# A change to a kernel

A Trainium2 kernel in raw Bass. Each change is traced through the code before it is run; then its result is given, and at the end why.

## The inputs

From the reference program:

~~~python
kernel_name = 'mk_xattn_ffn_d1_seqx_r4_36ae3f'
~~~

The reference program's inputs, by name, type and shape:

~~~text
x: float32 [4, 512, 512]
ctx_512: float32 [4, 512, 128]
L0_xattn_W0: float32 [8, 128, 64]
L0_xattn_a_self0: float32 [8, 64]
L0_xattn_a_neigh0: float32 [8, 64]
L0_xattn_b0: float32 [8, 64]
L0_xattn_W1: float32 [8, 512, 64]
L0_xattn_a_self1: float32 [8, 64]
L0_xattn_a_neigh1: float32 [8, 64]
L0_xattn_b1: float32 [8, 64]
L0_ffn_w_gating: float32 [2, 512, 2048]
L0_ffn_w_linear: float32 [2048, 512]
~~~

## The kernel

This version passes the check below. Parts that the changes do not touch are left out, as marked.

~~~python
from contextlib import ExitStack
import concourse.bass as bass
from concourse import mybir
P = 128
# ... lines 5 to 10 stand in the diff
LRELU_ALPHA = 0.2
MASK_VAL = -1e10
# ... lines 13 to 18 stand in the diff
    def add(self, k=1):
        self.n += k
        return self.base + self.n
def dense_program(nc, T):
    x, ctx_in, out = T["x"], T["ctx"], T["out"]
    B, N, D = x.shape
    FI = ctx_in.shape[2]
    H, _, O = T["W0"].shape
    HID = T["wg"].shape[2]
    NT = N // P
    KD = D // P
    HB = HID // P
    assert H * O == D and FI == P and N == 512 and D == 512
    with ExitStack() as st:
        def sb(name, shape, dt=F32):
            return st.enter_context(nc.sbuf_tensor("d_" + name, shape, dt))
        def ps(name, shape, dt=F32):
            return st.enter_context(nc.psum_tensor("d_" + name, shape, dt))
        def sem(name):
            return st.enter_context(nc.semaphore("d_" + name))
        ident = sb("ident", [P, P])
        ident_b = sb("ident_b", [P, P], BF16)
        ones8 = sb("ones8", [H, P])
        W = [sb("W0", [P, 1, D]), sb("W1", [P, KD, D])]
        a_self = sb("a_self", [P, 2, D])
        a_neigh = sb("a_neigh", [P, 2, D])
        bias = sb("bias", [P, 2, D])
        w_gating = sb("w_gating", [P, 2 * KD, HID], BF16)
        w_linear = sb("w_linear", [P, HB, D], BF16)
        x_t = sb("x_t", [P, NT, D])
        ctx_t = sb("ctx_t", [P, NT, FI])
        mask = sb("mask", [P, NT, N])
        in_T = sb("in_T", [P, KD, N])
        feat = sb("feat", [P, NT, D])
        attn_s = sb("attn_s", [P, NT, H])
        attn_n = sb("attn_n", [P, NT, H])
        attn_nT = sb("attn_nT", [H, N])
        attn_nT1 = sb("attn_nT1", [H, N])
        gat = sb("gat", [P, NT, D])
        work = sb("work", [P, NT, D])
        e1 = sb("e1", [P, N])
        e2 = sb("e2", [P, N])
        z = sb("z", [P, N])
        prob = sb("prob", [P, N])
        prob_T = sb("prob_T", [P, N])
        stat = sb("stat", [P, 8])
        bn6 = sb("bn6", [P, NT, 6])
        mv = sb("mv", [P, NT, 2])
        std = sb("std", [P, NT])
        rstd = sb("rstd", [P, NT])
        xq8 = sb("xq8", [P, NT, D], FP8)
        xqb = sb("xqb", [P, NT, D], BF16)
        x_T = sb("x_T", [P, KD, N], BF16)
        gate16 = sb("gate16", [P, N], BF16)
        gelu16 = sb("gelu16", [P, N], BF16)
        up16 = sb("up16", [P, N], BF16)
        act16 = sb("act16", [P, N], BF16)
        acts = sb("acts", [P, HB, N], BF16)
        y16 = sb("y16", [P, D], BF16)
        out_t = sb("out_t", [P, NT, D])
        ps_big = ps("ps_big", [P, 4, 512])
# ... lines 80 to 84 left out
        consts_loaded = sem("consts_loaded")
        ident_zero = sem("ident_zero")
        ident_ready = sem("ident_ready")
        w_staged = sem("w_staged")
        w_quant = sem("w_quant")
        inputs_loaded = sem("inputs_loaded")
        stored = sem("stored")
        vec = sem("vec")
        var_ready = sem("var_ready")
        std_ready = sem("std_ready")
        turned = sem("turned")
        turned_sb = sem("turned_sb")
        feat_ready = sem("feat_ready")
        feat_sb = sem("feat_sb")
        attn_ready = sem("attn_ready")
        attn_turned = sem("attn_turned")
        row_picked = sem("row_picked")
        row_spread = sem("row_spread")
        hvec = sem("hvec")
        max_ready = sem("max_ready")
        prob_ready = sem("prob_ready")
        prob_turned = sem("prob_turned")
        prob_T_ready = sem("prob_T_ready")
        agg_ready = sem("agg_ready")
        min_ready = sem("min_ready")
        exp_ready = sem("exp_ready")
        hidden_ready = sem("hidden_ready")
        xq_ready = sem("xq_ready")
        xq_turned = sem("xq_turned")
        x_T_ready = sem("x_T_ready")
        gate_ready = sem("gate_ready")
        gate16_ready = sem("gate16_ready")
        gelu_ready = sem("gelu_ready")
        acts_ready = sem("acts_ready")
        fvec = sem("fvec")
        down_ready = sem("down_ready")
        out_ready = sem("out_ready")
        STAGES = 2 * KD + HB // KD
        stage = work[:, :, :].rearrange("p a b -> p (a b)")
        q_c = feat[:, :, :].rearrange("p a b -> p (a b)")
        q_t = gat[:, :, :].rearrange("p a b -> p (a b)")
        wg_dram = T["wg"].rearrange("g (k p) n -> (g k) p n", p=P)
        wl_dram = T["wl"].rearrange("(c k p) n -> c p k n", p=P, k=KD)
        VEC_N, HVEC_N, FVEC_N = 31, 1 + 6 * NT, 6
        block = st.enter_context(nc.Block())
        @block.sync
        def _(sp):
            sp.dma_start(W[0][:, 0, :].rearrange("p (h o) -> p h o", h=H),
                         T["W0"].rearrange("h f o -> f h o")).then_inc(consts_loaded, 16)
            for k in range(KD):
                sp.dma_start(W[1][:, k, :].rearrange("p (h o) -> p h o", h=H),
                             T["W1"][:, k * P:(k + 1) * P, :].rearrange("h f o -> f h o")).then_inc(consts_loaded, 16)
            for l in range(2):
                for dst, name in ((a_self, "as"), (a_neigh, "an"), (bias, "b")):
                    row = T[f"{name}{l}"].rearrange("h o -> (h o)")
                    sp.dma_start(dst[:, l, :], row.partition_broadcast(P)).then_inc(consts_loaded, 16)
            with sp.Fori(0, 2 * KD) as c:
                sp.wait_ge(w_quant, c)
                sp.dma_start(stage, wg_dram[c]).then_inc(w_staged, 16)
            with sp.Fori(0, HB // KD) as c:
                sp.wait_ge(w_quant, c + 2 * KD)
                sp.dma_start(stage.rearrange("p (k n) -> p k n", k=KD), wl_dram[c]).then_inc(w_staged, 16)
            with sp.Fori(0, B) as b:
                sp.wait_ge(out_ready, b)
                sp.dma_start(x_t[:, :, :], x[b].rearrange("(t p) d -> p t d", p=P)).then_inc(inputs_loaded, 16)
                sp.dma_start(ctx_t[:, :, :], ctx_in[b].rearrange("(t p) d -> p t d", p=P)).then_inc(inputs_loaded, 16)
                sp.wait_ge(out_ready, b + 1)
                sp.dma_start(out[b].rearrange("(t p) d -> p t d", p=P), out_t[:, :, :]).then_inc(stored, 16)
            sp.wait_ge(stored, 16 * B)
        @block.gpsimd
        def _(pool):
            nc.gpsimd.memset(ones8[:, :], 1.0).then_inc(ident_zero, 1)
            nc.gpsimd.memset(ident[:, :], 0.0).then_inc(ident_zero, 1)
            pool.wait_ge(ident_zero, 2)
            nc.gpsimd.affine_select(out=ident[:, :], in_=ident[:, :], compare_op=ALU.not_equal, fill=1.0,
                                    base=0, pattern=[[-1, P]], channel_multiplier=1).then_inc(ident_ready, 1)
            pool.wait_ge(ident_ready, 1)
            nc.gpsimd.tensor_copy(ident_b[:, :], ident[:, :]).then_inc(ident_ready, 1)
# ... lines 163 to 229 left out
        def _(act):
            with act.Fori(0, B) as b:
                act.wait_ge(var_ready, b * 2 + 1)
                nc.scalar.activation(std[:, :], std[:, :], ACT.Sqrt).then_inc(std_ready, 1)
                for l in range(2):
                    for k in range(1 if l == 0 else KD):
                        act.wait_ge(turned, b * (1 + KD) + (k if l == 0 else 1 + k) + 1)
                        nc.scalar.copy(in_T[:, k, :], ps_T[:, :]).then_inc(turned_sb, 1)
                    act.wait_ge(feat_ready, b * 2 + l + 1)
                    for m in range(NT):
                        nc.scalar.copy(feat[:, m, :], ps_big[:, m, :]).then_inc(feat_sb, 1)
                    with act.Fori(0, H) as h:
                        for t in range(NT):
                            i = (b * (2 * H) + h + l * H) * NT + t
                            act.wait_ge(max_ready, i + 1)
                            nc.scalar.activation(prob[:, :], z[:, :], ACT.Exp, bias=stat[:, 0:1],
                                                 accum_out=stat[:, 1:2]).then_inc(prob_ready, 1)
                            act.wait_ge(prob_turned, i + 1)
                            nc.scalar.copy(prob_T[:, :], ps_pT[:, :]).then_inc(prob_T_ready, 1)
                    act.wait_ge(min_ready, b * 2 + l + 1)
                    nc.scalar.activation(work[:, :, :], work[:, :, :], ACT.Exp).then_inc(exp_ready, 1)
                act.wait_ge(var_ready, b * 2 + 2)
                nc.scalar.activation(std[:, :], std[:, :], ACT.Sqrt).then_inc(std_ready, 1)
                for c in range(KD // 2):
                    act.wait_ge(xq_turned, b * (KD // 2) + c + 1)
                    nc.scalar.copy(x_T[:, 2 * c:2 * c + 2, :],
                                   ps_Tb.rearrange("p (k n) -> p k n", k=2)).then_inc(x_T_ready, 1)
                with act.Fori(0, HB) as hb:
                    act.wait_ge(gate16_ready, b * HB + hb + 1)
                    nc.scalar.activation(gelu16[:, :], gate16[:, :], ACT.Gelu_apprx_tanh).then_inc(gelu_ready, 1)
        @block.vector
        def _(dve):
            V = nc.vector
# ... lines 263 to 268 left out
            wl = w_linear[:, :, :].rearrange("p a b -> p (a b)")
            for flat, first, n in ((wq, 0, 2 * KD), (wl, 2 * KD, HB // KD)):
                with dve.Fori(0, n) as c:
                    count = Count((c + first) * 3)
                    def step(ins):
                        ins.then_inc(vec, 1)
                        dve.wait_ge(vec, count.add())
                    dve.wait_ge(w_staged, (c + first + 1) * 16)
                    quantise(flat[:, bass.ds(c * HID, HID)], stage, q_c, q_t, step).then_inc(w_quant, 1)
            dve.wait_ge(w_quant, STAGES)
            dve.wait_ge(consts_loaded, 16 * (1 + KD + 6))
            dve.wait_ge(ident_ready, 2)
            with dve.Fori(0, B) as b:
                count = Count(b * VEC_N + 3 * STAGES)
                def step(ins):
                    ins.then_inc(vec, 1)
                    dve.wait_ge(vec, count.add())
                def spacer():
                    V.memset(stat[:, 7:8], 0.0)
                def moments(src, n):
                    for t in range(NT):
                        last = V.bn_stats(bn6[:, t, :], src[:, t, :])
                    step(last)
                    spacer()
                    for t in range(NT):
                        last = V.bn_aggr(mv[:, t, :], bn6[:, t, :])
                    step(last)
                    V.tensor_scalar(std[:, :], mv[:, :, 1], LN_EPS, None, ALU.add).then_inc(var_ready, 1)
                    dve.wait_ge(std_ready, b * 2 + n)
# ... lines 298 to 300 left out
                for t in range(NT):
                    last = V.tensor_scalar(work[:, t, :], x_t[:, t, :], mv[:, t, 0:1], rstd[:, t:t + 1],
# ... lines 303 to 306 left out
                for l in range(2):
                    dve.wait_ge(feat_sb, (b * 2 + l + 1) * NT)
                    for dst, a in ((attn_s, a_self), (attn_n, a_neigh)):
                        for m in range(NT):
                            last = V.tensor_tensor(work[:, m, :], feat[:, m, :], a[:, l, :], ALU.mult)
                        step(last)
                        for m in range(NT):
                            last = V.tensor_reduce(dst[:, m, :], work[:, m, :].rearrange("p (h o) -> p h o", h=H),
                                                   AX.X, ALU.add)
                        step(last)
                    V.tensor_copy(work[:, 0, 0:1], attn_n[:, 0, 0:1]).then_inc(attn_ready, 1)
                    dve.wait_ge(attn_turned, b * 2 + l + 1)
                    V.tensor_copy(attn_nT[:, :], ps_bc[0:H, :]).then_inc(vec, 1)
                    attn_nT_written = count.add()
                    with dve.Fori(0, H) as h:
                        j = b * (2 * H) + h + l * H
                        hcount = Count(j * HVEC_N)
                        def hstep(ins):
                            ins.then_inc(hvec, 1)
                            dve.wait_ge(hvec, hcount.add())
                        dve.wait_ge(vec, attn_nT_written)
                        V.tensor_scalar(attn_nT1[:, :], attn_nT[:, :], ident[0:H, bass.ds(h, 1)], None,
                                        ALU.mult).then_inc(row_picked, 1)
                        dve.wait_ge(row_spread, j + 1)
                        for t in range(NT):
                            i = j * NT + t
                            hstep(V.tensor_scalar(e1[:, :], ps_bc[:, :], attn_s[:, t, bass.ds(h, 1)], None, ALU.add))
                            hstep(V.scalar_tensor_tensor(out=e2[:, :], in0=e1[:, :], scalar=LRELU_ALPHA,
                                                         in1=e1[:, :], op0=ALU.mult, op1=ALU.max))
                            hstep(V.tensor_tensor(z[:, :], e2[:, :], mask[:, t, :], ALU.add))
                            hstep(V.tensor_reduce(stat[:, 2:3], z[:, :], AX.X, ALU.max))
                            V.tensor_scalar(stat[:, 0:1], stat[:, 2:3], -1.0, None, ALU.mult).then_inc(max_ready, 1)
                            dve.wait_ge(agg_ready, i + 1)
                            hstep(V.reciprocal(stat[:, 3:4], stat[:, 1:2]))
                            hstep(V.tensor_scalar(gat[:, t, bass.ds(h * O, O)], ps_agg[:, 0:O], stat[:, 3:4], None,
                                                  ALU.mult))
                        step_h = V.tensor_copy(stat[:, 4:5], stat[:, 3:4])
                        hstep(step_h)
                        assert hcount.n == HVEC_N
                    for t in range(NT):
                        last = V.tensor_tensor(gat[:, t, :], gat[:, t, :], bias[:, l, :], ALU.add)
                    step(last)
                    V.tensor_scalar(work[:, :, :], gat[:, :, :], 0.0, None, ALU.min).then_inc(min_ready, 1)
                    dve.wait_ge(exp_ready, b * 2 + l + 1)
                    last = V.scalar_tensor_tensor(out=gat[:, :, :], in0=work[:, :, :], scalar=-1.0, in1=gat[:, :, :],
                                                  op0=ALU.add, op1=ALU.max)
                    if l == 0:
                        last.then_inc(hidden_ready, 1)
                        dve.wait_ge(hidden_ready, b + 1)
                    else:
                        step(last)
                step(V.tensor_tensor(x_t[:, :, :], x_t[:, :, :], gat[:, :, :], ALU.add))
                moments(x_t, 2)
                spacer()
                for t in range(NT):
                    last = V.tensor_scalar(xq8[:, t, :], x_t[:, t, :], mv[:, t, 0:1], rstd[:, t:t + 1],
                                           ALU.subtract, ALU.mult, saturate=False)
                step(last)
                spacer()
                V.tensor_copy(xqb[:, :, :], xq8[:, :, :]).then_inc(xq_ready, 1)
                with dve.Fori(0, HB) as hb:
                    f = b * HB + hb
                    fcount = Count(f * FVEC_N)
                    def fstep(ins):
                        ins.then_inc(fvec, 1)
                        dve.wait_ge(fvec, fcount.add())
                    dve.wait_ge(gate_ready, b * HB + hb + 1)
                    V.tensor_copy(gate16[:, :], ps_big[:, 0, :]).then_inc(gate16_ready, 1)
                    fstep(V.tensor_copy(up16[:, :], ps_big[:, 1, :]))
                    dve.wait_ge(gelu_ready, f + 1)
                    fstep(V.tensor_tensor(act16[:, :], gelu16[:, :], up16[:, :], ALU.mult))
                    quantise(acts[:, bass.ds(hb, 1), :], act16[:, :], e1[:, :], e2[:, :], fstep).then_inc(acts_ready, 1)
                    fstep(V.tensor_copy(stat[:, 5:6], mv[:, 0, 0:1]))
                    assert fcount.n == FVEC_N
                dve.wait_ge(down_ready, b + 1)
                dve.wait_ge(stored, b * 16)
                for t in range(NT):
                    step(V.tensor_copy(y16[:, :], ps_big[:, t, :]))
                    ins = V.tensor_tensor(out_t[:, t, :], x_t[:, t, :], y16[:, :], ALU.add)
                    if t < NT - 1:
# ... lines 387 to 392 stand in the diff
def kernel(**inputs):
    import numpy as _np
    import concourse.bacc as _bacc
    from concourse import mybir as _mybir
    from concourse.bass_utils import run_bass_kernel_spmd as _run
    nc = _bacc.Bacc("TRN2", target_bir_lowering=False, num_devices=1)
    arrays, T = {}, {}
    for short, name in _INS.items():
        a = _np.ascontiguousarray(inputs[name])
# ... lines 402 to 407 stand in the diff
~~~

## The check

Each version is built for the chip and then run in the instruction-level simulator with its race detector on. The run must end, and the outputs must be finite and agree with the reference within bounds. A version can fail by a data race, a semaphore race, a deadlock, NaN or inf, wrong values, a read of memory that it has not written, or a refusal by the build. The simulator fills memory that was never written with NaN and refuses most reads of bytes that still belong to an earlier tile. The race detector takes semaphore waits and drains, with what follows from them, as order. Queue order serves between TensorE's matmuls and transposes, except in the row-tile case below; on another engine it does not order a compute instruction's write after an earlier compute instruction's read, whatever the distance. It also counts as data races, when nothing orders them, two engines on one PSUM bank and 32-partition quadrant, reads included; two matmuls from different row tiles of one tiling mode into one bank and quadrant; and two Pool instructions in which different Q7 cores both read or both write the same 16 partitions, the cores being counted from each operand's start partition. A wait on an engine's compute instruction covers its earlier compute instructions. Most reads of SBUF or PSUM bytes last written under another tensor's name are refused, padding included.

## Change 1, to the kernel above

~~~diff
--- before.py
+++ after.py
@@ -5,6 +5,10 @@
 F32 = mybir.dt.float32
 BF16 = mybir.dt.bfloat16
 FP8 = mybir.dt.float8e4
+U32 = mybir.dt.uint32
+I32 = mybir.dt.int32
+RADD = bass.bass_isa.ReduceOp.add
+RMAX = bass.bass_isa.ReduceOp.max
 ALU = mybir.AluOpType
 ACT = mybir.ActivationFunctionType
 AX = mybir.AxisListType
@@ -13,6 +17,7 @@
 LN_EPS = 1e-5
 E4M3_FLOOR = 1.5 * 2.0 ** -6
 E4M3_SHIFT = 2.0 ** 20
+ROUNDING = 10 * 2.0 ** -24 * -MASK_VAL
 class Count:
     def __init__(self, base):
         self.base, self.n = base, 0
@@ -387,6 +392,525 @@
                         step(ins)
                 ins.then_inc(out_ready, 1)
                 assert count.n == VEC_N
+def fast_program(nc, T, bad_flag):
+    x, ctx_in, out = T["x"], T["ctx"], T["out"]
+    B, N, D = x.shape
+    FI = ctx_in.shape[2]
+    H, _, O = T["W0"].shape
+    HID = T["wg"].shape[2]
+    NT, KD, HB = N // P, D // P, HID // P
+    NP = 2 * KD + HB // KD
+    RING = 3
+    DE = 4
+    with ExitStack() as st:
+        def sb(name, shape, dt=F32):
+            return st.enter_context(nc.sbuf_tensor("f_" + name, shape, dt))
+        def sem(name):
+            return st.enter_context(nc.semaphore("f_" + name))
+        ident = sb("ident", [P, P])
+        ident_b = sb("ident_b", [P, P], BF16)
+        ones = sb("ones", [P, 1])
+        x_t = sb("x_t", [P, B * NT, D])
+        top8 = sb("top8", [P, B * NT, 8])
+        at8 = sb("at8", [P, B * NT, 8], U32)
+        src1 = sb("src1", [P, B * NT], U32)
+        src2 = sb("src2", [P, B * NT], U32)
+        ctx_g = sb("ctx_g", [P, B * NT, FI])
+        ctx_T = sb("ctx_T", [P, 2, N])
+        W0 = sb("W0", [P, D])
+        W1 = sb("W1", [P, KD, D])
+        bias0 = sb("bias0", [P, KD])
+        bias1 = sb("bias1", [P, D])
+        h_T = sb("h_T", [P, 2, KD, N])
+        y = sb("y", [P, DE, N])
+        e = sb("e", [P, DE, N])
+        g = sb("g", [P, DE, N])
+        bn0 = sb("bn0", [P, B * NT, 6])
+        mv0 = sb("mv0", [P, B * NT, 2])
+        var0 = sb("var0", [P, B * NT])
+        std0 = sb("std0", [P, B * NT])
+        bn1 = sb("bn1", [P, B * NT, 6])
+        mv1 = sb("mv1", [P, B * NT, 2])
+        var1 = sb("var1", [P, B * NT])
+        std1 = sb("std1", [P, B * NT])
+        rstd1 = sb("rstd1", [P, B * NT])
+        xq8 = sb("xq8", [P, NT, D], FP8)
+        xqb = sb("xqb", [P, NT, D], BF16)
+        x_T = sb("x_T", [P, 2, KD, N], BF16)
+        stage = sb("stage", [P, RING, HID])
+        square = sb("square", [P, HID], BF16)
+        w_gating = sb("w_gating", [P, 2 * KD, HID], FP8)
+        w_linear = sb("w_linear", [P, HB, D], FP8)
+        gelu = sb("gelu", [P, 2, N], BF16)
+        acts = sb("acts", [P, 2, HB, N], FP8)
+        a_vec = sb("a_vec", [P, 2, 2, D])
+        prod = sb("prod", [P, 1 + KD, D])
+        score_w = sb("score_w", [P, 2, 1 + KD, H])
+        w0_abs = sb("w0_abs", [P, D])
+        ctx_all = prod[:, :, :].rearrange("p a b -> p (a b)")[:, 0:NT * B * FI]
+        w_sumsq = sb("w_sumsq", [P, NP])
+        out_sum = sb("out_sum", [P, B * NT])
+        bound = sb("bound", [P, 2 * (1 + KD) * H])
+        bound_all = sb("bound_all", [P, 2, 1 + KD, H])
+        w0_sum = sb("w0_sum", [P, D])
+        peak = sb("peak", [P, 2])
+        peak_all = sb("peak_all", [P, 2])
+        small = sb("small", [P, 64])
+        row = sb("row", [P, 4, B * NT])
+        ok = sb("ok", [P, 2 * B * NT + NP])
+        ok_min = sb("ok_min", [P, 1])
+        bad = sb("bad", [P, 1])
+        gat_ps = [st.enter_context(nc.psum_tensor(f"f_gat{i}", [P, 512], F32)) for i in range(2)]
+        gate_ps = [st.enter_context(nc.psum_tensor(f"f_gate{i}", [P, 512], F32)) for i in range(2)]
+        up_ps = [st.enter_context(nc.psum_tensor(f"f_up{i}", [P, 512], F32)) for i in range(2)]
+        down_ps = [st.enter_context(nc.psum_tensor(f"f_down{i}", [P, 512], F32)) for i in range(2)]
+        src_table = nc.dram_tensor("f_src_table", [B * N, 1], U32).ap()
+        x_loaded = [sem(f"x_loaded{b}") for b in range(B)]
+        W0_loaded = sem("W0_loaded")
+        W1_loaded = sem("W1_loaded")
+        bias_loaded = sem("bias_loaded")
+        late_loaded = sem("late_loaded")
+        stage_loaded = [sem(f"stage_loaded{i}") for i in range(RING)]
+        consts_zero = sem("consts_zero")
+        ident_ready = sem("ident_ready")
+        vec = sem("vec")
+        src1_ready = sem("src1_ready")
+        table_written = [sem(f"table_written{b}") for b in range(B)]
+        src2_loaded = [sem(f"src2_loaded{b}") for b in range(B)]
+        ctx_loaded = [sem(f"ctx_loaded{b}") for b in range(B)]
+        gat_ready = [sem(f"gat_ready{i}") for i in range(2)]
+        gat_free = [sem(f"gat_free{i}") for i in range(2)]
+        exp_ready = sem("exp_ready")
+        elu_done = sem("elu_done")
+        var0_ready = sem("var0_ready")
+        std0_ready = sem("std0_ready")
+        var_ready = sem("var_ready")
+        std_ready = sem("std_ready")
+        xq_ready = sem("xq_ready")
+        xqb_ready = sem("xqb_ready")
+        w_cast = sem("w_cast")
+        w_squared = sem("w_squared")
+        gate_up_ready = sem("gate_up_ready")
+        gelu_ready = sem("gelu_ready")
+        act_ready = sem("act_ready")
+        down_ready = sem("down_ready")
+        down_free = sem("down_free")
+        out_ready = sem("out_ready")
+        stored = sem("stored")
+        prod_ready = sem("prod_ready")
+        prod_used = sem("prod_used")
+        ctx_all_loaded = sem("ctx_all_loaded")
+        bound_ready = sem("bound_ready")
+        bounds_reduced = sem("bounds_reduced")
+        bad_ready = sem("bad_ready")
+        bad_summed = sem("bad_summed")
+        flag_ready = sem("flag_ready")
+        PLAN = ["C0", "C1", "D0", "D1", "E0", "C2", "D2", "E1", "X0", "C3", "D3", "U0", "E2", "X1",
+                "N0", "U1", "E3", "X2", "N1", "U2", "X3", "N2", "U3", "N3"]
+        tiles = [(s, i) for s in PLAN if s[0] in "CDEX" for i in range({"C": 1, "D": KD, "E": NT, "X": KD}[s[0]])]
+        GAT = {tile: (n % 2, n // 2 + 1) for n, tile in enumerate(tiles)}
+        ELU_TILES = [t for t in tiles if t[0][0] in "DE"]
+        ELU = {tile: n for n, tile in enumerate(ELU_TILES)}
+        E_COUNT = {tile: n + 1 for n, tile in enumerate(t for t in tiles if t[0][0] == "E")}
+        ACT_PLAN = ["C0", "C1", "D0", "W", "D1", "W", "E0", "S0", "C2", "D2", "W", "Q0", "E1", "S1", "X0", "C3", "D3",
+                    "W", "Q1", "U0", "E2", "S2", "X1", "Q2", "U1", "E3", "S3", "X2", "Q3", "U2", "X3", "U3"]
+        DVE_PLAN = ["D0", "D1", "E0", "D2", "L0", "E1", "D3", "L1", "U0", "E2", "N0", "L2", "U1", "F0", "E3", "N1", "L3",
+                    "U2", "N2", "G0", "U3", "N3"]
+        block = st.enter_context(nc.Block())
+        @block.sync
+        def _(sp):
+            sp.dma_start(x_t[:, 0:NT, :], x[0].rearrange("(t p) d -> p t d", p=P)).then_inc(x_loaded[0], 16)
+            sp.dma_start(x_t[:, NT:2 * NT, :], x[1].rearrange("(t p) d -> p t d", p=P)).then_inc(x_loaded[1], 16)
+            sp.dma_start(W0[:, :].rearrange("p (h o) -> p h o", h=H),
+                         T["W0"].rearrange("h f o -> f h o")).then_inc(W0_loaded, 16)
+            for b in range(2, B):
+                sp.dma_start(x_t[:, b * NT:(b + 1) * NT, :],
+                             x[b].rearrange("(t p) d -> p t d", p=P)).then_inc(x_loaded[b], 16)
+            sp.dma_start(bias0[:, :], T["b0"].rearrange("h o -> (h o)").rearrange("(k p) -> p k", p=P),
+                         allow_slow_non_contiguous=True).then_inc(bias_loaded, 16)
+            sp.dma_start(bias1[:, :], T["b1"].rearrange("h o -> (h o)").partition_broadcast(P)).then_inc(bias_loaded, 16)
+            for k in range(KD):
+                sp.dma_start(W1[:, k, :].rearrange("p (h o) -> p h o", h=H),
+                             T["W1"][:, k * P:(k + 1) * P, :].rearrange("h f o -> f h o")).then_inc(W1_loaded, 16)
+            wg_dram = T["wg"].rearrange("g (k p) n -> (g k) p n", p=P)
+            wl_dram = T["wl"].rearrange("(c k p) n -> c p k n", p=P, k=KD)
+            for i in range(NP):
+                if i >= RING:
+                    sp.wait_ge(w_cast, i - RING + 1)
+                    sp.wait_ge(w_squared, i - RING + 1)
+                if i < 2 * KD:
+                    ins = sp.dma_start(stage[:, i % RING, :], wg_dram[i])
+                else:
+                    ins = sp.dma_start(stage[:, i % RING, :].rearrange("p (k n) -> p k n", k=KD), wl_dram[i - 2 * KD])
+                ins.then_inc(stage_loaded[i % RING], 16)
+            for l in range(2):
+                for s, name in enumerate(("as", "an")):
+                    sp.dma_start(a_vec[:, s, l, :],
+                                 T[f"{name}{l}"].rearrange("h o -> (h o)").partition_broadcast(P)).then_inc(late_loaded, 16)
+            for b in range(B):
+                for t in range(NT):
+                    sp.wait_ge(out_ready, b * NT + t + 1)
+                    sp.dma_start(out[b, t * P:(t + 1) * P, :], x_t[:, b * NT + t, :]).then_inc(stored, 16)
+            sp.wait_ge(stored, 16 * B * NT)
+        @block.gpsimd
+        def _(pool):
+            G = nc.gpsimd
+            G.memset(ones[:, :], 1.0).then_inc(consts_zero, 1)
+            G.memset(ident[:, :], 0.0).then_inc(consts_zero, 1)
+            pool.wait_ge(consts_zero, 2)
+            G.affine_select(out=ident[:, :], in_=ident[:, :], compare_op=ALU.not_equal, fill=1.0,
+                            base=0, pattern=[[-1, P]], channel_multiplier=1).then_inc(ident_ready, 1)
+            pool.wait_ge(ident_ready, 1)
+            G.tensor_copy(ident_b[:, :], ident[:, :]).then_inc(ident_ready, 1)
+            ctx_rows = ctx_in.rearrange("b n f -> (b n) f")
+            def compose(b):
+                pool.wait_ge(table_written[b], 16)
+                for t in range(b * NT, (b + 1) * NT):
+                    G.indirect_dma_start(src2[:, t:t + 1], None, src_table,
+                                         bass.IndirectOffsetOnAxis(ap=src1[:, t:t + 1], axis=0)).then_inc(src2_loaded[b], 16)
+            def gather(b):
+                pool.wait_ge(src2_loaded[b], 16 * NT)
+                for t in range(b * NT, (b + 1) * NT):
+                    G.indirect_dma_start(ctx_g[:, t, :], None, ctx_rows,
+                                         bass.IndirectOffsetOnAxis(ap=src2[:, t:t + 1], axis=0)).then_inc(ctx_loaded[b], 16)
+            def cast(i):
+                pool.wait_ge(stage_loaded[i % RING], 16 * (i // RING + 1))
+                dst = w_gating[:, i, :] if i < 2 * KD else \
+                    w_linear[:, (i - 2 * KD) * KD:(i - 2 * KD + 1) * KD, :].rearrange("p a b -> p (a b)")
+                G.tensor_copy(dst, stage[:, i % RING, :], saturate=False).then_inc(w_cast, 1)
+            compose(0)
+            compose(1)
+            gather(0)
+            gather(1)
+            compose(2)
+            compose(3)
+            gather(2)
+            gather(3)
+            for i in range(NP):
+                cast(i)
+            pool.wait_ge(late_loaded, 16 * 4)
+            for s in range(2):
+                if s:
+                    pool.wait_ge(prod_used, s)
+                for c in range(1 + KD):
+                    w = W0[:, :] if c == 0 else W1[:, c - 1, :]
+                    G.tensor_tensor(prod[:, c, :], w, a_vec[:, s, min(c, 1), :], ALU.mult).then_inc(prod_ready, 1)
+            pool.wait_ge(prod_used, 2)
+            pool.dma_start(ctx_all.rearrange("p (t f) -> p t f", f=FI),
+                           ctx_rows.rearrange("(t p) f -> p t f", p=P)).then_inc(ctx_all_loaded, 16)
+            pool.wait_ge(bound_ready, 3)
+            G.partition_all_reduce(bound_all[:, :, :, :].rearrange("p s c h -> p (s c h)"), bound[:, :], P, RADD).then_inc(bounds_reduced, 1)
+            G.partition_all_reduce(w0_sum[:, :], w0_abs[:, :], P, RADD).then_inc(bounds_reduced, 1)
+            G.partition_all_reduce(peak_all[:, :], peak[:, :], P, RMAX).then_inc(bounds_reduced, 1)
+        @block.tensor
+        def _(pe):
+            def take(tile):
+                bank, n = GAT[tile]
+                if n > 1:
+                    pe.wait_ge(gat_free[bank], n - 1)
+                return gat_ps[bank], gat_ready[bank]
+            pe.wait_ge(ident_ready, 2)
+            for step in PLAN:
+                kind, b = step[0], int(step[1])
+                if kind == "C":
+                    pe.wait_ge(ctx_loaded[b], 16 * NT)
+                    dst, ready = take((step, 0))
+                    for t in range(NT):
+                        mm = pe.transpose(dst[:, t * P:(t + 1) * P], ctx_g[:, b * NT + t, :], ident[:, :])
+                    mm.then_inc(ready, 1)
+                elif kind == "D":
+                    pe.wait_ge(W0_loaded, 16)
+                    bank, n = GAT[(f"C{b}", 0)]
+                    pe.wait_ge(gat_free[bank], n)
+                    for k in range(KD):
+                        dst, ready = take((step, k))
+                        pe.matmul(dst[:, :], W0[:, k * P:(k + 1) * P], ctx_T[:, b % 2, :],
+                                  start=True, stop=True).then_inc(ready, 1)
+                elif kind == "E":
+                    pe.wait_ge(W1_loaded, 16 * KD)
+                    for k in range(KD - 2, KD):
+                        bank, n = GAT[(f"D{b}", k)]
+                        pe.wait_ge(gat_free[bank], n)
+                    for t in range(NT):
+                        dst, ready = take((step, t))
+                        for k in range(KD):
+                            mm = pe.matmul(dst[:, :], h_T[:, b % 2, k, t * P:(t + 1) * P], W1[:, k, :],
+                                           start=(k == 0), stop=(k == KD - 1))
+                        mm.then_inc(ready, 1)
+                elif kind == "X":
+                    pe.wait_ge(xqb_ready, b + 1)
+                    for k in range(KD):
+                        dst, ready = take((step, k))
+                        for t in range(NT):
+                            mm = pe.transpose(dst[:, :].bitcast(BF16)[:, t * P:(t + 1) * P],
+                                              xqb[:, t, k * P:(k + 1) * P], ident_b[:, :])
+                        mm.then_inc(ready, 1)
+                elif kind == "U":
+                    for k in range(KD - 2, KD):
+                        bank, n = GAT[(f"X{b}", k)]
+                        pe.wait_ge(gat_free[bank], n)
+                    pe.wait_ge(w_cast, 2 * KD)
+                    for hb in range(HB):
+                        i = b * HB + hb
+                        if i >= 2:
+                            pe.wait_ge(act_ready, i - 1)
+                        for dst, first in ((gate_ps[i % 2], 0), (up_ps[i % 2], KD)):
+                            for k in range(KD):
+                                mm = pe.matmul(dst[:, :], w_gating[:, first + k, hb * P:(hb + 1) * P],
+                                               x_T[:, b % 2, k, :], start=(k == 0), stop=(k == KD - 1))
+                        mm.then_inc(gate_up_ready, 1)
+                else:
+                    pe.wait_ge(w_cast, NP)
+                    pe.wait_ge(act_ready, HB * (b + 1))
+                    for t in range(NT):
+                        i = b * NT + t
+                        if i >= 2:
+                            pe.wait_ge(down_free, i - 1)
+                        for k in range(HB):
+                            mm = pe.matmul(down_ps[i % 2][:, :], acts[:, b % 2, k, t * P:(t + 1) * P], w_linear[:, k, :],
+                                           start=(k == 0), stop=(k == HB - 1))
+                        mm.then_inc(down_ready, 1)
+            pe.wait_ge(bad_ready, 1)
+            pe.matmul(gat_ps[0][0:1, 0:1], bad[:, 0:1], ones[:, 0:1], start=True, stop=True).then_inc(bad_summed, 1)
+        @block.scalar
+        def _(act):
+            S = nc.scalar
+            def full(tile):
+                bank, n = GAT[tile]
+                act.wait_ge(gat_ready[bank], n)
+                return gat_ps[bank], gat_free[bank]
+            squares = iter(range(NP))
+            def square_next():
+                i = next(squares, None)
+                if i is not None:
+                    if i:
+                        act.wait_ge(w_squared, i)
+                    act.wait_ge(stage_loaded[i % RING], 16 * (i // RING + 1))
+                    S.activation(square[:, :], stage[:, i % RING, :], ACT.Square,
+                                 accum_out=w_sumsq[:, i:i + 1]).then_inc(w_squared, 1)
+            def c_part(b):
+                src, free = full((f"C{b}", 0))
+                S.copy(ctx_T[:, b % 2, :], src[:, :]).then_inc(free, 1)
+            for b in range(B):
+                act.wait_ge(src1_ready, b + 1)
+                act.dma_start(src_table[b * N:(b + 1) * N, :].rearrange("(t p) o -> p (t o)", p=P),
+                              src1[:, b * NT:(b + 1) * NT], allow_slow_non_contiguous=True).then_inc(table_written[b], 16)
+            act.wait_ge(bias_loaded, 32)
+            def exp_part(tile, bias_ap=None):
+                n = ELU[tile]
+                if n >= DE:
+                    last = ELU_TILES[n - DE]
+                    if last[0][0] == "D":
+                        act.wait_ge(gat_free[GAT[last][0]], GAT[last][1])
+                    else:
+                        act.wait_ge(elu_done, E_COUNT[last])
+                if bias_ap is not None:
+                    src, _ = full(tile)
+                    S.activation(e[:, n % DE, :], src[:, :], ACT.Exp, bias=bias_ap).then_inc(exp_ready, 1)
+                else:
+                    act.wait_ge(gat_free[GAT[tile][0]], GAT[tile][1])
+                    S.activation(e[:, n % DE, :], y[:, n % DE, :], ACT.Exp).then_inc(exp_ready, 1)
+            def sqrt_part(b):
+                if b == B - 1:
+                    act.wait_ge(var0_ready, 1)
+                    S.activation(std0[:, :], var0[:, :], ACT.Sqrt).then_inc(std0_ready, 1)
+                act.wait_ge(var_ready, b + 1)
+                S.activation(std1[:, b * NT:(b + 1) * NT], var1[:, b * NT:(b + 1) * NT], ACT.Sqrt).then_inc(std_ready, 1)
+            def widen(b):
+                act.wait_ge(xq_ready, b + 1)
+                S.copy(xqb[:, :, :], xq8[:, :, :]).then_inc(xqb_ready, 1)
+            for step in ACT_PLAN:
+                kind, b = step[0], int(step[1:] or 0)
+                if kind == "C":
+                    c_part(b)
+                elif kind == "D":
+                    for k in range(KD):
+                        exp_part((step, k), bias0[:, k:k + 1])
+                elif kind == "E":
+                    for t in range(NT):
+                        exp_part((step, t))
+                        square_next()
+                elif kind == "S":
+                    sqrt_part(b)
+                elif kind == "Q":
+                    widen(b)
+                elif kind == "W":
+                    square_next()
+                elif kind == "X":
+                    for k in range(KD):
+                        src, free = full((step, k))
+                        S.copy(x_T[:, b % 2, k, :], src[:, :].bitcast(BF16)[:, 0:N]).then_inc(free, 1)
+                else:
+                    for hb in range(HB):
+                        i = b * HB + hb
+                        act.wait_ge(gate_up_ready, i + 1)
+                        if i >= 2:
+                            act.wait_ge(act_ready, i - 1)
+                        S.activation(gelu[:, i % 2, :], gate_ps[i % 2][:, :], ACT.Gelu_apprx_tanh).then_inc(gelu_ready, 1)
+        @block.vector
+        def _(dve):
+            V = nc.vector
+            count = Count(0)
+            done = {}
+            def did(name, ins):
+                ins.then_inc(vec, 1)
+                done[name] = count.add()
+            def after(*names):
+                dve.wait_ge(vec, max(done[n] for n in names))
+            def step(ins):
+                did("step", ins)
+                after("step")
+            for b in range(B):
+                dve.wait_ge(x_loaded[b], 16)
+                for t in range(b * NT, (b + 1) * NT):
+                    did(("max", t), V.max(top8[:, t, :], x_t[:, t, :]))
+                for t in range(b * NT, (b + 1) * NT):
+                    after(("max", t))
+                    ins = V.max_index(at8[:, t, :], top8[:, t, :], x_t[:, t, :])
+                step(ins)
+                V.tensor_scalar(src1[:, b * NT:(b + 1) * NT], at8[:, b * NT:(b + 1) * NT, 0], float(b * N),
+                                float(b * N + N - 1), ALU.add, ALU.min).then_inc(src1_ready, 1)
+            for t in range(B * NT):
+                ins = V.bn_stats(bn0[:, t, :], x_t[:, t, :])
+            step(ins)
+            for t in range(B * NT):
+                ins = V.bn_aggr(mv0[:, t, :], bn0[:, t, :])
+            step(ins)
+            V.tensor_scalar(var0[:, :], mv0[:, :, 1], LN_EPS, None, ALU.add).then_inc(var0_ready, 1)
+            def layer0(b):
+                for s in range(KD + 1):
+                    if s < KD:
+                        tile = (f"D{b}", s)
+                        n = ELU[tile]
+                        dve.wait_ge(exp_ready, n + 1)
+                        did(("min", n), V.tensor_scalar(e[:, n % DE, :], e[:, n % DE, :], 1.0, -1.0, ALU.min, ALU.add))
+                    if s >= 1:
+                        tile = (f"D{b}", s - 1)
+                        n, (bank, _) = ELU[tile], GAT[tile]
+                        after(("min", n))
+                        V.scalar_tensor_tensor(out=h_T[:, b % 2, s - 1, :], in0=gat_ps[bank][:, :],
+                                               scalar=bias0[:, s - 1:s], in1=e[:, n % DE, :],
+                                               op0=ALU.add, op1=ALU.max).then_inc(gat_free[bank], 1)
+            def layer1(b):
+                for s in range(NT + 4):
+                    if s < NT:
+                        tile = (f"E{b}", s)
+                        n, (bank, count_) = ELU[tile], GAT[tile]
+                        dve.wait_ge(gat_ready[bank], count_)
+                        V.tensor_tensor(y[:, n % DE, :], gat_ps[bank][:, :], bias1[:, :], ALU.add).then_inc(gat_free[bank], 1)
+                    if 1 <= s < NT + 1:
+                        n = ELU[(f"E{b}", s - 1)]
+                        dve.wait_ge(exp_ready, n + 1)
+                        did(("min", n), V.tensor_scalar(e[:, n % DE, :], e[:, n % DE, :], 1.0, -1.0, ALU.min, ALU.add))
+                    if 2 <= s < NT + 2:
+                        tile = (f"E{b}", s - 2)
+                        n = ELU[tile]
+                        after(("min", n))
+                        dve.wait_ge(gat_free[GAT[tile][0]], GAT[tile][1])
+                        V.scalar_tensor_tensor(out=g[:, n % DE, :], in0=y[:, n % DE, :], scalar=0.0,
+                                               in1=e[:, n % DE, :], op0=ALU.max, op1=ALU.add).then_inc(elu_done, 1)
+                    if 3 <= s < NT + 3:
+                        tile = (f"E{b}", s - 3)
+                        n, t = ELU[tile], b * NT + s - 3
+                        dve.wait_ge(elu_done, E_COUNT[tile])
+                        did(("x", t), V.tensor_tensor(x_t[:, t, :], x_t[:, t, :], g[:, n % DE, :], ALU.add))
+                    if s >= 4:
+                        t = b * NT + s - 4
+                        after(("x", t))
+                        did(("bn", t), V.bn_stats(bn1[:, t, :], x_t[:, t, :]))
+                after(("bn", b * NT + NT - 1))
+                for t in range(b * NT, (b + 1) * NT):
+                    ins = V.bn_aggr(mv1[:, t, :], bn1[:, t, :])
+                step(ins)
+                V.tensor_scalar(var1[:, b * NT:(b + 1) * NT], mv1[:, b * NT:(b + 1) * NT, 1], LN_EPS, None,
+                                ALU.add).then_inc(var_ready, 1)
+            def normalise(b):
+                dve.wait_ge(std_ready, b + 1)
+                step(V.reciprocal(rstd1[:, b * NT:(b + 1) * NT], std1[:, b * NT:(b + 1) * NT]))
+                if b:
+                    dve.wait_ge(xqb_ready, b)
+                for t in range(NT):
+                    i = b * NT + t
+                    ins = V.tensor_scalar(xq8[:, t, :], x_t[:, i, :], mv1[:, i, 0:1], rstd1[:, i:i + 1],
+                                          ALU.subtract, ALU.mult, saturate=False)
+                ins.then_inc(xq_ready, 1)
+            def activations(b):
+                for hb in range(HB):
+                    i = b * HB + hb
+                    dve.wait_ge(gelu_ready, i + 1)
+                    V.tensor_tensor(acts[:, b % 2, hb, :], up_ps[i % 2][:, :], gelu[:, i % 2, :], ALU.mult,
+                                    saturate=False).then_inc(act_ready, 1)
+            def output(b):
+                for t in range(b * NT, (b + 1) * NT):
+                    dve.wait_ge(down_ready, t + 1)
+                    V.scalar_tensor_tensor(out=x_t[:, t, :], in0=down_ps[t % 2][:, :], scalar=1.0, in1=x_t[:, t, :],
+                                           op0=ALU.mult, op1=ALU.add, accum_out=out_sum[:, t:t + 1]).then_inc(out_ready, 1)
+            def score_weights():
+                for s in range(2):
+                    dve.wait_ge(prod_ready, (1 + KD) * (s + 1))
+                    for c in range(1 + KD):
+                        ins = V.tensor_reduce(score_w[:, s, c, :], prod[:, c, :].rearrange("p (h o) -> p h o", h=H),
+                                              AX.X, ALU.add)
+                    ins.then_inc(prod_used, 1)
+                dve.wait_ge(prod_used, 2)
+                flat = score_w[:, :, :, :].rearrange("p s c h -> p (s c h)")
+                V.scalar_tensor_tensor(out=bound[:, :], in0=flat, scalar=-1.0, in1=flat,
+                                       op0=ALU.mult, op1=ALU.max).then_inc(bound_ready, 1)
+                V.scalar_tensor_tensor(out=w0_abs[:, :], in0=W0[:, :], scalar=-1.0, in1=W0[:, :],
+                                       op0=ALU.mult, op1=ALU.max).then_inc(bound_ready, 1)
+                dve.wait_ge(ctx_all_loaded, 16)
+                V.tensor_reduce(peak[:, 0:1], ctx_all, AX.X, ALU.max, apply_absolute_value=True)
+                V.tensor_reduce(peak[:, 1:2], bias0[:, :], AX.X, ALU.max, apply_absolute_value=True).then_inc(bound_ready, 1)
+            def check_rows():
+                rows = B * NT
+                dve.wait_ge(bounds_reduced, 3)
+                dve.wait_ge(std0_ready, 1)
+                s = [small[:, 8 * i:8 * i + 1] for i in range(8)]
+                step(V.tensor_reduce(small[:, 2:4], bound_all[:, :, 0, :], AX.X, ALU.max))
+                step(V.tensor_tensor(s[1], small[:, 2:3], small[:, 3:4], ALU.add))
+                step(V.tensor_reduce(row[:, 0:1, :].rearrange("p a (s h) -> p (a s) h", s=2),
+                                     bound_all[:, :, 1:, :].rearrange("p s c h -> p s h c"), AX.X, ALU.add))
+                step(V.tensor_reduce(small[:, 4:6], row[:, 0:1, :].rearrange("p a (s h) -> p (a s) h", s=2), AX.X, ALU.max))
+                step(V.tensor_tensor(s[2], small[:, 4:5], small[:, 5:6], ALU.add))
+                step(V.tensor_reduce(s[3], w0_sum[:, :], AX.X, ALU.max))
+                step(V.tensor_scalar(s[4], s[3], peak_all[:, 0:1], peak_all[:, 1:2], ALU.mult, ALU.add))
+                step(V.tensor_scalar(s[4], s[4], 1.0, None, ALU.max))
+                step(V.tensor_tensor(s[5], s[1], peak_all[:, 0:1], ALU.mult))
+                step(V.scalar_tensor_tensor(out=s[6], in0=s[2], scalar=s[4], in1=s[5], op0=ALU.mult, op1=ALU.add))
+                step(V.tensor_scalar(s[7], s[6], 2.0 * 1.01, 200.0 + ROUNDING, ALU.mult, ALU.add))
+                step(V.reciprocal(row[:, 0, :], std0[:, :]))
+                step(V.tensor_tensor(row[:, 1, :], top8[:, :, 0], top8[:, :, 1], ALU.subtract))
+                step(V.tensor_tensor(row[:, 1, :], row[:, 1, :], row[:, 0, :], ALU.mult))
+                step(V.tensor_tensor(row[:, 2, :], top8[:, :, 0], mv0[:, :, 0], ALU.subtract))
+                step(V.tensor_tensor(row[:, 2, :], row[:, 2, :], row[:, 0, :], ALU.mult))
+                step(V.tensor_scalar(row[:, 2, :], row[:, 2, :], ROUNDING, s[7], ALU.mult, ALU.add))
+                step(V.tensor_scalar(row[:, 1, :], row[:, 1, :], -0.999 * MASK_VAL, None, ALU.mult))
+                step(V.tensor_tensor(ok[:, 0:rows], row[:, 1, :], row[:, 2, :], ALU.is_gt))
+                dve.wait_ge(w_squared, NP)
+                step(V.tensor_scalar(ok[:, rows:rows + NP], w_sumsq[:, :], 0.99 * 240.0 ** 2, None, ALU.is_lt))
+            for name in DVE_PLAN:
+                kind, b = name[0], int(name[1])
+                {"D": layer0, "E": layer1, "L": normalise, "U": activations, "N": output,
+                 "F": lambda _: score_weights(), "G": lambda _: check_rows()}[kind](b)
+            dve.wait_ge(out_ready, B * NT)
+            step(V.tensor_tensor(row[:, 3, :], out_sum[:, :], out_sum[:, :], ALU.subtract))
+            step(V.tensor_scalar(ok[:, B * NT + NP:], row[:, 3, :], 0.0, None, ALU.is_equal))
+            step(V.tensor_reduce(ok_min[:, :], ok[:, :], AX.X, ALU.min))
+            V.tensor_scalar(bad[:, :], ok_min[:, :], -1.0, 1.0, ALU.mult, ALU.add).then_inc(bad_ready, 1)
+            dve.wait_ge(bad_summed, 1)
+            V.tensor_scalar(bad_flag[0:1, 0:1], gat_ps[0][0:1, 0:1], 1.0, None, ALU.min).then_inc(flag_ready, 1)
+            dve.wait_ge(flag_ready, 1)
+def program(nc, T):
+    with ExitStack() as st:
+        bad_flag = st.enter_context(nc.sbuf_tensor("bad_flag", [P, 2], I32))
+        fast_program(nc, T, bad_flag)
+        redo = nc.values_load(bad_flag[0:1, 0:1], min_val=0, max_val=1)
+        with nc.If(redo > 0):
+            dense_program(nc, T)
+        with nc.Else():
+            for engine in (nc.sync, nc.scalar, nc.vector, nc.tensor, nc.gpsimd):
+                engine.nop()
+        nc.all_engine_barrier()
 _INS = {"x": "x", "ctx": "ctx_512", "W0": "L0_xattn_W0", "as0": "L0_xattn_a_self0", "an0": "L0_xattn_a_neigh0",
         "b0": "L0_xattn_b0", "W1": "L0_xattn_W1", "as1": "L0_xattn_a_self1", "an1": "L0_xattn_a_neigh1",
         "b1": "L0_xattn_b1", "wg": "L0_ffn_w_gating", "wl": "L0_ffn_w_linear"}
@@ -402,6 +926,6 @@
         arrays[f"in_{name}_dram"] = a
         T[short] = nc.dram_tensor(f"in_{name}_dram", a.shape, _mybir.dt.from_np(a.dtype), kind="ExternalInput").ap()
     T["out"] = nc.dram_tensor("out_dram", inputs["x"].shape, _mybir.dt.float32, kind="ExternalOutput").ap()
-    dense_program(nc, T)
+    program(nc, T)
     r = _run(nc, [arrays], core_ids=[0])
     return r.results[0]["out_dram"]
~~~

### Trace

1. Hunks in order.
- Hunk 1 adds the names U32, I32, RADD and RMAX.
- Hunk 2 adds the constant ROUNDING.
- Hunk 3 adds `fast_program` with new SBUF tensors, eight PSUM tensors (`gat_ps`, `gate_ps`, `up_ps`, `down_ps`, two each), a DRAM table `src_table`, about 60 semaphores and five engine streams. It also adds `program`, which loads `bad_flag` and branches to `dense_program` or to nops.
- Hunk 4 calls `program` in place of `dense_program`.

2. Shapes. `stage` holds HID floats and is viewed as `(k n)` with k=KD=4 and n=512, so HID=2048, HB=16 and NP=8+4=12. PLAN names batches 0 to 3, so B=4, NT=4 and B*NT=16. `row[:, 0:1, :]` is split as (s h) with s=2, so 2H=16 and H=8, which agrees with the name `ones8 [H, P]`.

3. Does SBUF fit? Bytes per partition:
- x_t 32768, ctx_g 8192, ctx_T 4096, W0 2048, W1 8192, bias1 2048, h_T 16384: 73728.
- y, e and g 24576: 98304. xq8 2048, xqb 4096, x_T 8192: 112640.
- stage 24576, square 4096, w_gating 16384, w_linear 8192: 165888.
- gelu 2048, acts 16384, a_vec 8192, prod 10240: 202752. w0_abs and w0_sum 4096, the two identities 768: 207616.
- The small tensors come to about 4308, giving 211924; rounding them to 32 bytes adds about 200.

The Trainium skill's SBUF page gives about 208 KiB usable, 212992 bytes. The sum fits with under 1 KiB to spare. PSUM is eight tensors of [P, 512] fp32, one bank each, so exactly eight banks.

4. Start-up. DVE loops over b=0..3: it waits `x_loaded[b]`, runs max and max_index, steps, then increments `src1_ready`. ACT waits `src1_ready` at 1..4 and writes `table_written[b]`. Pool's `compose(b)` waits 16 on it, and `gather(b)` waits 16*4=64 on `src2_loaded[b]`. None of these needs a later phase, so the chain runs.

5. Ring of weights. Piece 3 waits `w_cast` >= 1 and `w_squared` >= 1. Pool casts 0..11 in order after the gathers. ACT squares: one after D0, one after D1, four in E0, one after D2, four in E1, one after D3, which is 12. Piece 11 waits 9 of each. The `square` scratch is guarded by `wait_ge(w_squared, i)`. All 12 are finished before ACT's U0, so PE's `w_cast` waits of 8 and 12 can be met.

6. Shared banks `gat_ps`. Tiles alternate banks in PLAN order: C0 is bank 0 use 1, C1 is bank 1 use 1, D0 tile 0 is bank 0 use 2. `take` waits `gat_free[bank]` at n-1. Each free for use n comes only after `gat_ready` n, so ACT's and DVE's increments cannot be confused. In D, DVE reads the bank after `exp_ready`, which follows ACT's read. No bank meeting is found there.

7. Buffer reuse up to U0. Does exp overwrite a live `e` slot? ACT waits for the release of tile n-4, through `gat_free` for a D tile or `elu_done` for an E tile. Does `h_T[0]` for D2 overwrite E0's operand? DVE waits `exp_ready`, which follows `gat_ready` of a D2 matmul queued on PE behind E0. Is `xqb` rewritten early? Q1 on ACT follows X0, whose `gat_ready` waits cover PE's transposes. `xq8` for b=1 waits `xqb_ready` 1. These close on those lines.

8. Progress through the plans. ACT S0 waits `var_ready` 1 from DVE E0. DVE L0 then waits `std_ready` 1, and Q0 waits `xq_ready` 1. PE X0 waits `xqb_ready` 1. PE U0 needs X0's frees from ACT, then issues hb=0 and 1 freely, and hb=2 waits `act_ready` >= 1. ACT's gelu and DVE's U0 supply these: hb=15 waits 14. `act_ready` reaches 16. E2 and X1 then pass: DVE E2 precedes N0, and DVE L2 is not needed for X1, since Q1 stands before U0 on ACT and L1 before U0 on DVE. So PE reaches N0.

9. N0 on PE. It waits `w_cast` 12 and `act_ready` 16, both met. For t=0, i=0: no wait, 16 matmuls into `down_ps[0]`, `down_ready` becomes 1. For t=1, i=1: `down_ps[1]`, `down_ready` 2. For t=2, i=2: `if i >= 2: pe.wait_ge(down_free, i - 1)`, that is `down_free` >= 1. Who increments `down_free`?

10. The consumer of the down banks is `output`: `dve.wait_ge(down_ready, t + 1)`, then a `V.scalar_tensor_tensor` reading `down_ps[t % 2]`, ending `.then_inc(out_ready, 1)`. The increment goes to `out_ready`. Elsewhere `down_free` stands only in `down_free = sem("down_free")` and in PE's wait. No ACT, Pool, SP or DVE line of `fast_program`, which is printed whole, names it, so it stays at 0.

11. Follow-through. DVE N0 handles t=0 and t=1, bringing `out_ready` to 2, then waits `down_ready` >= 3. PE is stopped before the third group, so that value never arrives. SP stores two tiles and waits `out_ready` 3. ACT can go on to X1 and Q2, but Q2 needs `xq_ready` 3 from DVE's L2, which stands after N0. Pool finishes its casts and the first products, then waits `prod_used` 1, which DVE's F0 would give. The wait is on PE's only stream, so no schedule avoids it, and the branch to the dense path is never reached.

12. Could something fail earlier? PE's U matmuls pair FP8 weights with BF16 activations; the Trainium skill's TensorE page states no rule against that pairing. Pool's `partition_all_reduce` and the check rows come after the stop, so they do not run. DVE writes `bad_flag` only at the end, also unreached. In `layer1`, `y` and `g` slots are rewritten only after `exp_ready`, `elu_done` or `vec` waits that cover the earlier reads. No race is found among the accesses executed before N0.

13. Weighing. The fault certain on every schedule is the wait on `down_free`, which has no increment: PE, DVE and SP stop at the third down tile of batch 0. The remaining doubts are the narrow SBUF margin and the mixed matmul dtypes, and both rank below it. The forecast is a hang.

Verdict before the run: it deadlocks (chance of passing: 2 in 100).

### Result

The version deadlocked.

~~~text
DeadlockException: Deadlock detected!
simulate(): machine quiescent with 49 timeline(s) still parked — deadlock:
  core 0 I-102: parked on SemWait { wait: SyncWait { sync_type: semaphore, id: 146, ant_name: Some("f_out_ready"), wait_mode: sem_ge_imm, wait_value: Some(3), wait_reg: None }, receive_overhead_ns: 0 }
  core 0 I-1600: parked on SemWait { wait: SyncWait { sync_type: semaphore, id: 137, ant_name: Some("f_xq_ready"), wait_mode: sem_ge_imm, wait_value: Some(3), wait_reg: None }, receive_overhead_ns: 8 }
  core 0 I-2145: parked on SemWait { wait: SyncWait { sync_type: semaphore, id: 144, ant_name: Some("f_down_ready"), wait_mode: sem_ge_imm, wait_value: Some(3), wait_reg: None }, receive_overhead_ns: 7 }
  core 0 I-275: parked on SemWait { wait: SyncWait { sync_type: semaphore, id: 149, ant_name: Some("f_prod_used"), wait_mode: sem_ge_imm, wait_value: Some(1), wait_reg: None }, receive_overhead_ns: 35 }
[cut]
~~~

## Trying a fix

Steps 9 to 11 found it: `f_down_ready` parked at 3 is DVE's `output`, `f_out_ready` at 3 SP, `f_xq_ready` at 3 ACT, `f_prod_used` at 1 Pool. PE's `down_free` wait lies in the cut part. The existing `out_ready` already marks each bank's release.

~~~diff
--- before.py
+++ after.py
@@ -666,5 +666,5 @@
                         i = b * NT + t
                         if i >= 2:
-                            pe.wait_ge(down_free, i - 1)
+                            pe.wait_ge(out_ready, i - 1)
                         for k in range(HB):
                             mm = pe.matmul(down_ps[i % 2][:, :], acts[:, b % 2, k, t * P:(t + 1) * P], w_linear[:, k, :],
~~~

DVE raises `out_ready` to i - 1 when it finishes reading tile i - 2, the last user of `down_ps[i % 2]`, so PE may then overwrite that bank. The counts run on across batches, and DVE's later increments follow those counted. The remaining plans appear to make progress. The risk is in code never yet reached: the Pool reductions, the row check, the final PSUM read and the branch on `bad_flag`. Chance of passing: 87 in 100.

The patched version passed the check.

The pass confirms the cure: `out_ready` is raised by the same DVE instruction that reads the bank, so PE waits for no more than that instruction, and no overlap or part of the change is given up. The printed lines show no second slip of this kind, and `down_free` is left declared and unused. The result does not say whether the dense branch ran, and the patched version was not run on a chip.

## Why change 1 failed

The rule comes from the code: a wait for a count above zero on a semaphore that nothing increments is never met. Before the change these lines did not exist, since `kernel` called `dense_program` alone, whose vector stream waits on `down_ready` and raises `out_ready`. A chip would hang as well; the Trainium skill's page on hangs names an unsatisfiable semaphore wait as a cause.

The trace in hindsight. Step 10 decided it, by searching for an increment of the awaited semaphore; step 11 predicted the four printed waits with their values.

The SBUF sum in step 3 recounts to 211924 bytes against about 208 KiB. The patched version leaves every buffer and matmul operand as it was, so its pass settles for the check both doubts of step 13: the space fits, and FP8 weights with BF16 activations are accepted. Step 11's unreached branch rests on the code; the message does not print it.

To carry over. When a change adds a program with many new semaphores, list for each awaited semaphore the instruction that increments it, and evaluate the first wait whose value is above zero. For a buffer that is written again, check that the count the writer waits for is raised by the reader or by an instruction ordered after its read, as `act_ready` is for ACT's read of `gate_ps`.
